# A change to a kernel

A Trainium2 kernel in Tile for eight cores. Each change is traced through the code before it is run; then its result is given, and at the end why.

## The inputs

From the reference program:

~~~python
kernel_name = 'mk_seq_preln_d1_jaxref_r8_ccb9d7'
~~~

The reference program's inputs, by name, type and shape, before any split over the cores:

~~~text
L0_attn_x: bfloat16 [4, 256, 256]
L0_attn_wq: bfloat16 [2048, 256]
L0_attn_wk: bfloat16 [512, 256]
L0_attn_wv: bfloat16 [512, 256]
L0_attn_wo: bfloat16 [256, 2048]
L0_ffn_W1: bfloat16 [1024, 256]
L0_ffn_W2: bfloat16 [256, 1024]
L0_ffn_W3: bfloat16 [1024, 256]
~~~

## The kernel

This version passes the check below.

~~~python
import itertools
import numpy as np
import ml_dtypes
import concourse.bass as bass
from concourse import mybir
from concourse.libnrt import PhysicalAddress
from concourse.replica_groups import get_dma_mask_from_physical, logical_to_physical_core_id
BF = mybir.dt.bfloat16
F32 = mybir.dt.float32
AF = mybir.ActivationFunctionType
ALU = mybir.AluOpType
def input_shard_spec():
    g = ("core_b", "hbm")
    every = ("core_a", "core_b", "hbm")
    return {
        "L0_attn_x": ("core_a", None, None),
        "L0_attn_wq": (g, None),
        "L0_attn_wk": (g, None),
        "L0_attn_wv": (g, None),
        "L0_attn_wo": (None, g),
        "L0_ffn_W1": (every, None),
        "L0_ffn_W2": (every, None),
        "L0_ffn_W3": (every, None),
    }
def _hadamard(n):
    h = np.ones((1, 1), np.float32)
    while h.shape[0] < n:
        h = np.block([[h, h], [h, -h]])
    return h
def _constants():
    bf = ml_dtypes.bfloat16
    c = {}
    pos = np.arange(256, dtype=np.float64)
    inv = 1.0 / 10000.0 ** (np.arange(0, 128, 2, dtype=np.float64) / 128)
    ang = np.concatenate([inv, inv])[:, None] * pos[None, :]
    c["trig"] = np.concatenate([np.cos(ang), np.sin(ang)], axis=1)
    h8 = _hadamard(8)
    mix = np.zeros((32, 4, 2, 8, 32), np.float32)
    for g in range(2):
        for al in range(4):
            for a in range(8):
                mix[:, al, g, a, :] = h8[a, 2 * al + g] * np.eye(32) / 32.0
    fold = np.zeros((128, 144), np.float32)
    for r in range(8):
        for p in range(16):
            for twice in range(2):
                fold[16 * r + p, 64 * twice + 32 * (r // 4) + p + 16] = 1.0
    c["late"] = np.concatenate([mix.reshape(128, 512), _hadamard(128), fold, fold / 4.0], axis=1)
    diff = pos[None, :] - pos[:128, None]
    masks = np.zeros((8, 128, 1024), np.float64)
    for core in range(8):
        for h in range(4):
            lam = 2.0 ** (-8.0 * (4 * (core % 4) + h + 1) / 16)
            masks[core, :, 256 * h:256 * h + 256] = np.where(diff >= 0, np.exp(-lam * np.maximum(diff, 0)), 0.0)
    c["mask"] = masks
    return {k: np.ascontiguousarray(v).astype(bf) for k, v in c.items()}
def kernel(tc, ins, outs):
    nc = tc.nc
    consts = {k: nc.inline_tensor(v, name="kc_" + k) for k, v in _constants().items()}
    pid = nc.sync.partition_id()
    groups = [list(range(8))]
    x_in = ins["L0_attn_x"]
    out_rows = outs[0].rearrange("b s d -> (b s) d")
    with (
        tc.sbuf_pool(name="sb", bufs=1) as sb,
        tc.psum_pool(name="ps", bufs=1) as ps,
    ):
        def S(shape, dt, name):
            return sb.tile(shape, dt, name=name)
        ring = itertools.cycle(range(6))
        def P(shape, dt, name, bank=None):
            bank = next(ring) if bank is None else bank
            return ps.tile(shape, dt, name=name, tag=f"bank{bank}", bufs=1)
        x_sb = [S([128, 2, 256], BF, f"x_sb{b}") for b in range(2)]
        xp = [S([128, 2, 256], BF, f"xp{b}") for b in range(2)]
        part = [S([128, 2, 256], BF, f"part{b}") for b in range(2)]
        parts = [S([128, 2, 256], BF, f"parts{b}") for b in range(2)]
        fino = [S([128, 128], BF, f"fino{b}") for b in range(2)]
        fin = [[S([128, 2, 256], BF, f"fin{b}{pair}") for pair in range(2)] for b in range(2)]
        ident_t = S([128, 128], BF, "ident")
        ident = ident_t[:]
        trig_t = S([128, 2, 256], BF, "trig")
        trig = trig_t[:]
        late = S([128, 928], BF, "late")
        mix = late[:, 0:512].rearrange("p (g c) -> p g c", g=2)
        had = late[:, 512:640]
        fold = late[:, 640:784]
        fold4 = late[:, 784:928]
        core_t = S([128, 1024], BF, "core_t")
        mask = core_t[:].rearrange("p (h c) -> p h c", h=4)
        wq = S([128, 4, 256], BF, "wq")
        wk = S([128, 256], BF, "wk")
        wv = S([128, 256], BF, "wv")
        wo = S([128, 2, 512], BF, "wo")
        w1 = S([128, 256], BF, "w1")
        w3 = S([128, 256], BF, "w3")
        w2 = S([128, 2, 128], BF, "w2")
        agi = S([128, 512], BF, "agi")
        ag = S([128, 8, 512], BF, "ag")
        ag2 = S([128, 8, 256], BF, "ag2")
        hid = [S([128, 8, 64], BF, f"hid{b}") for b in range(2)]
        xc2 = [S([128, 256], BF, f"xc2{b}") for b in range(2)]
        dg = [S([128, 64], BF, f"dg{b}") for b in range(2)]
        agi2 = S([128, 256], BF, "agi2")
        half = S([128, 4], F32, "half")
        warm = S([128, 128], BF, "warm")
        wqT = S([128, 2, 4, 128], BF, "wqT")
        wkT = S([128, 2, 128], BF, "wkT")
        wvT = S([128, 2, 128], BF, "wvT")
        woT = S([128, 4, 256], BF, "woT")
        xnT = S([128, 2, 512], BF, "xnT")
        ET = mybir.EngineType
        with (
            tc.collective(
                replica_groups=groups, shared_outs=[t[:] for t in (ag, ag2, *xp, *parts, *fin[0], *fin[1])], sems=9
            ) as cc,
            tc.manual_schedule(engines={ET.PE, ET.Activation, ET.DVE, ET.Pool, ET.SP}),
        ):
            sems = iter(cc.sems)
            def send(dst, src, **kw):
                sem = next(sems)
                inc = cc.remote_dma_broadcast_einops(dst, src, remote_sem=sem, **kw)
                cc.wait_inc(sem, inc, acquire=[dst])
            pending = {}
            def send_piece(key, dsts, piece, src, last, **kw):
                if key not in pending:
                    pending[key] = [next(sems), 0]
                pending[key][1] += cc.remote_dma_broadcast_einops(piece, src, remote_sem=pending[key][0], **kw)
                if last:
                    cc.wait_inc(*pending[key], acquire=[d[:] for d in dsts])
            nc.vector.memset(warm[:], 0.0)
            for b in range(2):
                nc.vector.memset(xc2[b][64:128], 0.0)
                nc.vector.memset(dg[b][64:128], 0.0)
            nc.vector.memset(wk[:, 0:1], 0.0)
            nc.vector.memset(half[:], -0.5)
            for t in (*fin[0], *fin[1]):
                nc.vector.memset(t[:], 0.0)
            nc.sync.dma_start(out=x_sb[0][:], in_=x_in[0].rearrange("(h p) d -> p h d", p=128))
            nc.scalar.dma_start(out=wk[:], in_=ins["L0_attn_wk"][:, :])
            nc.scalar.preload_act_table_set("silu_and_others")
            wq_in = ins["L0_attn_wq"].rearrange("(h e) d -> e h d", e=128)
            for hp in range(2):
                nc.sync.dma_start(out=wq[:, 2 * hp:2 * hp + 2], in_=wq_in[:, 2 * hp:2 * hp + 2])
            nc.sync.dma_start(out=x_sb[1][:], in_=x_in[1].rearrange("(h p) d -> p h d", p=128))
            nc.sync.dma_start(out=wv[:], in_=ins["L0_attn_wv"][:, :])
            for c in range(2):
                nc.sync.dma_start(out=trig_t[:, c], in_=consts["trig"][:, 256 * c:256 * c + 256])
            my_mask = consts["mask"][bass.ds(pid, 1)].rearrange("o p c -> (o p) c")
            for c in (slice(0, 512), slice(512, 1024)):
                nc.sync.dma_start(out=core_t[:, c], in_=my_mask[:, c])
            nc.gpsimd.memset(ident, 1.0)
            nc.gpsimd.affine_select(
                out=ident, in_=ident, pattern=[[-1, 128]], compare_op=ALU.is_equal, fill=0.0, base=0,
                channel_multiplier=1,
            )
            nc.gpsimd.dma_start(out=w1[:], in_=ins["L0_ffn_W1"][:, :])
            nc.gpsimd.dma_start(out=w3[:], in_=ins["L0_ffn_W3"][:, :])
            nc.gpsimd.dma_start(
                out=w2[:], in_=ins["L0_ffn_W2"].rearrange("d (a g p) -> (d a) g p", g=2, p=128)
            )
            nc.gpsimd.dma_start(out=late[:], in_=consts["late"][:, :])
            for k in range(2):
                nc.sync.dma_start(out=wo[:, k], in_=ins["L0_attn_wo"][128 * k:128 * k + 128, :])
            spin_t = P([128, 512], F32, "spin", bank=6)
            def spin(n, cols=128):
                for _ in range(n):
                    nc.tensor.matmul(spin_t[:, 0:cols], warm[:], warm[:, 0:cols], start=True, stop=True)
            mv_t = S([128, 4, 2], F32, "mv")
            ve_t, rs_t, rsq_t = [S([128, 4], F32, n) for n in ("ve", "rs", "rsq")]
            ln = []
            for b in range(2):
                two = slice(2 * b, 2 * b + 2)
                ln.append(dict(
                    st=S([128, 2, 6], F32, f"st{b}"), mv=mv_t[:, two], rs=rs_t[:, two], rs2=rsq_t[:, two],
                    xn=S([128, 2, 256], BF, f"xn{b}"), nm=S([128, 1], F32, f"nm{b}"),
                ))
            def ln1_stats(b, hs=(0, 1)):
                t = ln[b]
                for h in hs:
                    nc.vector.bn_stats(out=t["st"][:, h, :], in_=x_sb[b][:, h, :])
            def ln1_aggr(b, h):
                t = ln[b]
                nc.vector.bn_aggr(out=t["mv"][:, h, :], in_=t["st"][:, h, :])
            def ln1_mean(b):
                junk = S([128, 256], BF, f"junk{b}")
                nc.scalar.activation(
                    junk[:], x_sb[b][:, 1, :], AF.Identity, scale=-1.0 / 256, accum_out=ln[b]["nm"][:]
                )
            def ln1_scales():
                nc.gpsimd.tensor_scalar(out=ve_t[:], in0=mv_t[:, :, 1], scalar1=1e-5, scalar2=None, op0=ALU.add)
                nc.gpsimd.tensor_tensor(out=rs_t[:], in0=ve_t[:], in1=half[:], op=ALU.pow)
                nc.gpsimd.tensor_tensor(out=rsq_t[:], in0=rs_t[:], in1=rs_t[:], op=ALU.mult)
            def ln1_center(b):
                t = ln[b]
                nc.vector.tensor_scalar(
                    out=t["xn"][:, 0, :], in0=x_sb[b][:, 0, :], scalar1=t["mv"][:, 0, 0:1], scalar2=None,
                    op0=ALU.subtract,
                )
                mean, op = (t["nm"][:], ALU.add) if b == 0 else (t["mv"][:, 1, 0:1], ALU.subtract)
                nc.vector.tensor_scalar(
                    out=t["xn"][:, 1, :], in0=x_sb[b][:, 1, :], scalar1=mean, scalar2=None, op0=op
                )
            def x_transpose(b, pX):
                for h in range(2):
                    for dh in range(2):
                        nc.tensor.transpose(
                            pX[dh][:, 128 * h:128 * h + 128], ln[b]["xn"][:, h, 128 * dh:128 * dh + 128], ident
                        )
            kr = [S([128, 2, 256], BF, f"kr{b}") for b in range(2)]
            qr = [S([128, 2, 4, 256], BF, f"qr{b}") for b in range(2)]
            kk = [S([128, 2, 256], BF, f"kk{b}") for b in range(2)]
            qq = [S([128, 4, 256], BF, f"qq{b}") for b in range(2)]
            v = [S([128, 2, 128], BF, f"v{b}") for b in range(2)]
            def proj_k(b):
                pk = P([128, 256], F32, f"pk{b}")
                for dh in range(2):
                    nc.tensor.matmul(
                        pk[:], wkT[:, dh], xnT[:, dh, 256 * b:256 * b + 256], start=dh == 0, stop=dh == 1
                    )
                nc.scalar.copy(kk[b][:, 0], pk[:])
                nc.scalar.copy(kk[b][0:64, 1], pk[64:128])
                nc.scalar.mul(kk[b][64:128, 1], pk[0:64], -1.0)
            def proj_q(b, hp):
                proj_q_out(b, hp, proj_q_mm(b, hp))
            def proj_q_mm(b, hp):
                pq = P([128, 2, 256], F32, f"pq{b}{hp}")
                for u in range(2):
                    for dh in range(2):
                        nc.tensor.matmul(
                            pq[:, u], wqT[:, dh, 2 * hp + u], xnT[:, dh, 256 * b:256 * b + 256],
                            start=dh == 0, stop=dh == 1,
                        )
                return pq
            def proj_q_out(b, hp, pq):
                nc.scalar.copy(qq[b][:, 2 * hp:2 * hp + 2], pq[:])
            def proj_v(b):
                pv = P([128, 2, 128], F32, f"pv{b}")
                for jt in range(2):
                    for dh in range(2):
                        c = 256 * b + 128 * jt
                        nc.tensor.matmul(
                            pv[:, jt], xnT[:, dh, c:c + 128], wvT[:, dh], start=dh == 0, stop=dh == 1
                        )
                return pv
            def proj_v_out(b, pv):
                for jt in range(2):
                    nc.scalar.mul(v[b][:, jt], pv[:, jt], ln[b]["rs2"][:, jt:jt + 1])
            kcs = [[S([128, 2, 256], BF, f"k{n}{b}") for n in "cs"] for b in range(2)]
            def rope_k(b):
                kc, ks = kcs[b]
                for m in range(2):
                    for n in range(2):
                        nc.vector.tensor_tensor(out=kcs[b][n][:, m], in0=kk[b][:, m], in1=trig[:, n], op=ALU.mult)
                nc.vector.tensor_tensor(out=kr[b][:, 0], in0=kc[:, 0], in1=ks[:, 1], op=ALU.subtract)
                nc.vector.tensor_tensor(out=kr[b][:, 1], in0=kc[:, 1], in1=ks[:, 0], op=ALU.add)
            def rope_q(b, hp, n, eng):
                u = slice(2 * hp, 2 * hp + 2)
                eng.tensor_tensor(
                    out=qr[b][:, n, u], in0=qq[b][:, u], in1=trig[:, n:n + 1, :].to_broadcast([128, 2, 256]),
                    op=ALU.mult,
                )
            p0 = [S([128, 4, 256], BF, f"p0{b}") for b in range(2)]
            p1 = [S([128, 4, 128], BF, f"p1{b}") for b in range(2)]
            oT = [S([128, 4, 256], BF, f"oT{b}") for b in range(2)]
            s0 = {}
            def scores_mm(b, hp, bank=None, ns=(0, 1)):
                u = slice(2 * hp, 2 * hp + 2)
                if 0 in ns:
                    s0[b, hp] = P([128, 2, 256], F32, f"s0{b}{hp}", bank=bank)
                for n in ns:
                    nc.tensor.matmul(s0[b, hp][:], kr[b][:, n, 0:128], qr[b][:, n, u], start=n == 0, stop=n == 1)
            def scores_mask(b, hp):
                u = slice(2 * hp, 2 * hp + 2)
                nc.vector.tensor_tensor(out=p0[b][:, u], in0=s0[b, hp][:], in1=mask[:, u], op=ALU.mult)
            def scores_late(b):
                s1 = P([128, 4, 128], F32, f"s1{b}")
                for n in range(2):
                    nc.tensor.matmul(
                        s1[:], kr[b][:, n, 128:256], qr[b][:, n, :, 128:256], start=n == 0, stop=n == 1
                    )
                if b == 0:
                    s1c = S([128, 4, 128], BF, f"s1c{b}")
                    nc.scalar.copy(s1c[:], s1[:])
                    return lambda: nc.gpsimd.tensor_tensor(out=p1[b][:], in0=s1c[:], in1=mask[:, :, 0:128], op=ALU.mult)
                else:
                    for u in (slice(0, 2), slice(2, 4)):
                        nc.vector.tensor_tensor(out=p1[b][:, u], in0=s1[:, u], in1=mask[:, u, 0:128], op=ALU.mult)
            po = {}
            def values_a(b, hps=(0, 1)):
                for hp in hps:
                    po[b, hp] = P([128, 2, 256], F32, f"po{b}{hp}")
                    nc.tensor.matmul(
                        po[b, hp][:], v[b][:, 0], p0[b][:, 2 * hp:2 * hp + 2], start=True, stop=False
                    )
            def values_b(b, hps=(0, 1)):
                for hp in hps:
                    nc.tensor.matmul(
                        po[b, hp][:, :, 128:256], v[b][:, 1], p1[b][:, 2 * hp:2 * hp + 2], start=False, stop=True
                    )
            def values_out(b):
                if b == 0:
                    for h in range(4):
                        nc.scalar.copy(oT[b][:, h], po[b, h // 2][:, h % 2])
                else:
                    nc.scalar.copy(oT[b][:, 0:2], po[b, 0][:])
                    nc.vector.tensor_copy(oT[b][:, 2:4], po[b, 1][:])
            py = {}
            def out_proj_mm(b, t, hs):
                n = 1 + t
                for c in range(n):
                    cols = slice(256 // n * c, 256 // n * (c + 1))
                    if 0 in hs:
                        py[b, t, c] = P([128, 256 // n], F32, f"py{b}{t}{c}")
                    for h in hs:
                        nc.tensor.matmul(
                            py[b, t, c][:], oT[b][:, h, 128 * t:128 * t + 128], woT[:, h, cols],
                            start=h == 0, stop=h == 3,
                        )
            def out_proj(b, t, hs=range(4)):
                out_proj_mm(b, t, hs)
                rs = ln[b]["rs"][:, t:t + 1]
                if t == 0:
                    nc.vector.tensor_scalar(out=part[b][:, t], in0=py[b, t, 0][:], scalar1=rs, scalar2=None, op0=ALU.mult)
                else:
                    nc.vector.tensor_scalar(
                        out=part[b][:, t, 0:128], in0=py[b, t, 0][:], scalar1=rs, scalar2=None, op0=ALU.mult
                    )
                    nc.scalar.mul(part[b][:, t, 128:256], py[b, t, 1][:], rs)
            def exchange(b, t):
                send(parts[b][:, t], part[b][:, t], rearrange="R (S p) f -> S (R p) f")
            w2v = ag2[:].rearrange("p r (a d) -> p r a d", a=8)
            xcT = [S([128, 2, 64], BF, f"xcT{b}") for b in range(2)]
            xn2T = [S([128, 2, 64], BF, f"xn2T{b}") for b in range(2)]
            px = [None, None]
            gates = {}
            def fold_x(b):
                px[b] = P([128, 256], F32, f"px{b}", bank=tail["px"][b])
                for t in range(2):
                    nc.tensor.matmul(
                        px[b][:], fold4[:, 16 - 16 * t:144 - 16 * t], xp[b][:, t], start=t == 0, stop=False
                    )
            def fold_in(b):
                for t in range(2):
                    nc.tensor.matmul(
                        px[b][:], fold[:, 16 - 16 * t:144 - 16 * t], parts[b][:, t], start=False, stop=t == 1
                    )
            ln2_t = []
            for b in range(2):
                ln2_t.append((
                    S([128, 6], F32, f"st2{b}"), S([128, 2], F32, f"mv2{b}"), S([128, 1], F32, f"rv2{b}"),
                    xc2[b], dg[b],
                ))
            def ln2_stats(b):
                nc.vector.bn_stats(out=ln2_t[b][0][:], in_=px[b][:])
            def ln2_aggr(b):
                nc.vector.bn_aggr(out=ln2_t[b][1][:], in_=ln2_t[b][0][:])
            rs2 = [S([128, 1], F32, f"rs2{b}") for b in range(2)]
            def ln2_root(b):
                _, mv2, rv2, _, _ = ln2_t[b]
                nc.vector.tensor_scalar(out=rv2[:], in0=mv2[:, 1:2], scalar1=1e-5, scalar2=None, op0=ALU.add)
                nc.gpsimd.tensor_tensor(out=rs2[b][:], in0=rv2[:], in1=half[:, 0:1], op=ALU.pow)
            def ln2_center(b):
                _, mv2, _, xc2, _ = ln2_t[b]
                nc.scalar.activation(xc2[0:64], px[b][0:64], AF.Identity, bias=mv2[0:64, 0:1], scale=-1.0)
            def ln2_diag(b):
                nc.vector.tensor_scalar(
                    out=dg[b][0:64], in0=ident[0:64, 0:64], scalar1=rs2[b][0:64], scalar2=None, op0=ALU.mult
                )
            def ln2_turn(b, plain):
                xc2, dg = ln2_t[b][3:5]
                key = "pC" if plain else "pN"
                if key not in gates:
                    gates[key] = P([128, 2, 2, 64], F32, key, bank=tail[key])
                pN = gates[key][:, b]
                for dh in range(2):
                    nc.tensor.matmul(
                        pN[:, dh], xc2[:, 128 * dh:128 * dh + 128], ident[:, 0:64] if plain else dg[:],
                        start=True, stop=True,
                    )
            def ln2_turned(b, plain):
                dst, src = (xcT if plain else xn2T)[b][:], gates["pC" if plain else "pN"][:, b]
                if plain:
                    nc.scalar.mul(dst, src, -1.0)
                else:
                    nc.vector.tensor_scalar(out=dst, in0=src, scalar1=-1.0, scalar2=None, op0=ALU.mult)
            def ffn_up(b, n, some=range(8)):
                src = (xn2T, xcT)[n][b]
                width = 4 if b or n else 8
                for a in some:
                    if a % width == 0:
                        pg = P([128, width, 64], F32, f"pg{b}{n}{a}", bank=tail["pg"][b][n][a // width])
                        for lo in range(0, width, 4):
                            gates[b, n, a + lo] = pg[:, lo:lo + 4]
                    for dh in range(2):
                        c = 256 * n + 128 * dh
                        nc.tensor.matmul(
                            gates[b, n, a // 4 * 4][:, a % 4], ag[:, a, c:c + 128], src[:, dh],
                            start=dh == 0, stop=dh == 1,
                        )
            sg = [S([128, 8, 64], BF, f"sg{b}") for b in range(2)]
            def ffn_silu(b, lo, hi):
                nc.scalar.activation(sg[b][:, lo:hi], gates[b, 0, lo], AF.Silu)
            lin = [S([128, 8, 64], BF, f"lin{b}") for b in range(2)]
            def ffn_lin(b, lo, copy):
                copy(lin[b][:, lo:lo + 4], gates[b, 1, lo])
            def ffn_mix(b, lo, hi):
                nc.vector.tensor_tensor(
                    out=hid[b][:, lo:hi], in0=sg[b][:, lo:hi], in1=lin[b][:, lo:hi], op=ALU.mult
                )
            xr = [S([128, 128], F32, f"xr{b}") for b in range(2)]
            def keep_x(b):
                for c in range(2):
                    some = slice(64 * c, 64 * c + 64)
                    nc.scalar.copy(xr[b][some], px[b][some, 128 * c:128 * c + 128])
            pf = {}
            def ffn_down(b):
                pf[b] = P([128, 4, 32], F32, f"pf{b}", bank=tail["pf"][b])
                for a in range(8):
                    for c in range(2):
                        nc.tensor.matmul(
                            pf[b][64 * c:64 * c + 64], hid[b][:, a], w2v[:, 4 * c:4 * c + 4, a, :],
                            start=a == 0, stop=a == 7,
                        )
            def ffn_out(b):
                nc.vector.scalar_tensor_tensor(
                    out=fino[b][:], in0=pf[b][:].rearrange("p r d -> p (r d)"), scalar=rs2[b][:], in1=xr[b][:],
                    op0=ALU.mult, op1=ALU.add,
                )
            def gather():
                recv = [next(sems) for _ in range(2)]
                for arm in tc.SwitchCoreId([ET.Pool], n=128):
                    rank = arm.logical % 8
                    to = PhysicalAddress.from_phys(
                        logical_to_physical_core_id(arm.logical - rank, arm.node_id_4), node_id=arm.node_id_4
                    )
                    mask = get_dma_mask_from_physical(arm.pa.phys, to.phys)
                    lanes = [1 << k for k in range(16) if mask >> k & 1]
                    for b in range(2):
                        moves = []
                        for c in range(2):
                            for pair in range(2):
                                for t in range(2):
                                    p = 64 * c + 32 * pair + 16 * t
                                    dst = fin[b][pair][16 * rank:16 * rank + 16, t, 128 * c:128 * c + 128]
                                    moves.append(bass.RemoteDMATransfer(
                                        dma_engine_mask=lanes[len(moves)], srcs=[fino[b][p:p + 16]],
                                        dsts=[bass.Dst(dst, rid=to.rid, pnc=to.pnc, write_sem=recv[b].sem)],
                                    ))
                        cc.remote_dma_fused(moves)
                    for b in range(2):
                        if rank == 0:
                            cc.wait_inc(recv[b], 64, acquire=[t[:] for t in fin[b]])
            def store(b):
                for pair in range(2):
                    base = 512 * pair + 256 * b
                    queue = nc.scalar if b == 0 and pair == 1 else nc.sync
                    queue.dma_start(
                        out=out_rows[base:base + 256].rearrange("(h p) d -> p h d", p=128), in_=fin[b][pair][:]
                    )
            spin(21)
            ln1_mean(0)
            ln1_stats(0, [0])
            ln1_aggr(0, 0)
            ln1_center(0)
            pK = P([128, 2, 128], BF, "pK")
            pT = [P([128, 2, 2, 128], BF, f"pT{hp}") for hp in range(2)]
            def turn_wq(hp):
                for dh in range(2):
                    for u in range(2):
                        nc.tensor.transpose(
                            pT[hp][:, dh, u, :], wq[:, 2 * hp + u, 128 * dh:128 * dh + 128], ident
                        )
            turn_wq(0)
            for dh in range(2):
                nc.tensor.transpose(pK[:, dh, :], wk[:, 128 * dh:128 * dh + 128], ident)
            nc.scalar.copy(wkT[:], pK[:])
            pX = [P([128, 256], BF, f"pX0{dh}") for dh in range(2)]
            x_transpose(0, pX)
            ln1_stats(0, [1])
            ln1_stats(1, [0])
            ln1_aggr(0, 1)
            nc.scalar.copy(xnT[:, 0, 0:256], pX[0][:])
            nc.vector.tensor_copy(xnT[:, 1, 0:256], pX[1][:])
            nc.scalar.copy(wqT[:, :, 0:2], pT[0][:])
            ln1_stats(1, [1])
            turn_wq(1)
            nc.scalar.copy(wqT[:, 0, 2:4], pT[1][:, 0])
            proj_k(0)
            ln1_aggr(1, 0)
            ln1_aggr(1, 1)
            ln1_center(1)
            pq00 = proj_q_mm(0, 0)
            pX1 = P([128, 2, 256], BF, "pX1")
            x_transpose(1, [pX1[:, 0], pX1[:, 1]])
            nc.scalar.copy(xnT[:, :, 256:512], pX1[:])
            nc.vector.tensor_copy(wqT[:, 1, 2:4], pT[1][:, 1])
            pVW = P([128, 6, 128], BF, "pVW", bank=7)
            def turn_ffn(w, at):
                for dh in range(2):
                    nc.tensor.transpose(pVW[:, at + dh], w[:, 128 * dh:128 * dh + 128], ident)
            turn_ffn(wv, 0)
            proj_q_out(0, 0, pq00)
            proj_q(0, 1)
            turn_ffn(w1, 2)
            turn_ffn(w3, 4)
            proj_k(1)
            proj_q(1, 0)
            proj_q(1, 1)
            ln1_scales()
            for b in range(2):
                send_piece(
                    "x", xp, xp[b][:], x_sb[b][:], b == 1, rearrange="R (S p) t f -> S (R p) t f"
                )
            rope_k(0)
            rope_q(0, 0, 0, nc.vector)
            rope_q(0, 0, 1, nc.vector)
            rope_q(0, 1, 0, nc.vector)
            rope_q(0, 1, 1, nc.gpsimd)
            scores_mm(0, 0)
            nc.scalar.copy(wvT[:], pVW[:, 0:2])
            pO = P([128, 4, 2, 128], BF, "pO", bank=6)
            for h in range(4):
                for k in range(2):
                    nc.tensor.transpose(pO[:, h, k], wo[:, k, 128 * h:128 * h + 128], ident)
            nc.scalar.copy(agi[:], pVW[:, 2:6].rearrange("p a c -> p (a c)"))
            scores_mm(0, 1)
            rope_k(1)
            rope_q(1, 0, 0, nc.vector)
            rope_q(1, 1, 0, nc.vector)
            scores_mask(0, 0)
            rope_q(1, 0, 1, nc.gpsimd)
            late0_mask = scores_late(0)
            pv0 = proj_v(0)
            rope_q(1, 1, 1, nc.gpsimd)
            scores_mm(1, 0)
            pv1 = proj_v(1)
            send(ag[:], agi[:], repeat="R p f -> S p R f")
            late0_mask()
            proj_v_out(0, pv0)
            scores_mask(0, 1)
            scores_mm(1, 1, bank=7, ns=[0])
            values_a(0, [0])
            scores_mm(1, 1, ns=[1])
            proj_v_out(1, pv1)
            scores_mask(1, 0)
            scores_mask(1, 1)
            scores_late(1)
            values_a(0, [1])
            nc.scalar.copy(woT[:, 0:2], pO[:, 0:2].rearrange("p h k c -> p h (k c)"))
            nc.scalar.copy(woT[:, 2:4], pO[:, 2:4].rearrange("p h k c -> p h (k c)"))
            values_b(0)
            values_out(0)
            values_a(1)
            values_b(1, [0])
            out_proj_mm(0, 0, [0])
            values_b(1, [1])
            values_out(1)
            y = [next(ring) for _ in range(6)]
            tail = dict(
                px=[y[0], y[1]], pN=y[2], pC=7, pg=[[[y[3]], [y[4], 6]], [[y[4], y[0]], [y[5], 6]]], pf=[7, y[2]],
            )
            out_proj(0, 0, [1, 2, 3])
            exchange(0, 0)
            out_proj(0, 1)
            exchange(0, 1)
            out_proj(1, 0)
            exchange(1, 0)
            out_proj(1, 1)
            exchange(1, 1)
            fold_x(0)
            fold_in(0)
            ln2_stats(0)
            ln2_aggr(0)
            pM = P([128, 256], F32, "pM", bank=7)
            for g in range(2):
                nc.tensor.matmul(pM[:], w2[:, g], mix[:, g], start=g == 0, stop=g == 1)
            wm = S([128, 256], BF, "wm")
            nc.scalar.copy(wm[:], pM[:])
            ln2_center(0)
            ln2_root(0)
            fold_x(1)
            fold_in(1)
            ln2_stats(1)
            pH = P([128, 256], F32, "pH", bank=6)
            nc.tensor.matmul(pH[:], had, wm[:], start=True, stop=True)
            nc.scalar.copy(agi2[:], pH[:])
            send(ag2[:], agi2[:], repeat="R p f -> S p R f")
            ln2_turn(0, True)
            ln2_turned(0, True)
            ln2_diag(0)
            ln2_aggr(1)
            ln2_turn(0, False)
            ln2_root(1)
            ln2_center(1)
            ln2_turned(0, False)
            keep_x(0)
            ffn_up(0, 1)
            ln2_turn(1, True)
            ffn_up(0, 0, range(7))
            ln2_diag(1)
            ln2_turned(1, True)
            ffn_lin(0, 0, nc.scalar.copy)
            ffn_lin(0, 4, nc.vector.tensor_copy)
            ln2_turn(1, False)
            ffn_up(0, 0, range(7, 8))
            ln2_turned(1, False)
            for lo in (0, 4):
                ffn_silu(0, lo, lo + 4)
                ffn_mix(0, lo, lo + 4)
            ffn_up(1, 1)
            ffn_lin(1, 0, nc.scalar.copy)
            ffn_lin(1, 4, nc.vector.tensor_copy)
            ffn_up(1, 0)
            ffn_silu(1, 0, 4)
            ffn_silu(1, 4, 8)
            keep_x(1)
            ffn_down(0)
            ffn_mix(1, 0, 4)
            ffn_mix(1, 4, 8)
            ffn_out(0)
            ffn_down(1)
            ffn_out(1)
            gather()
            store(0)
            store(1)
~~~

## The check

Each version is built for the chip and then run in the instruction-level simulator with its race detector on. The run must end, and the outputs must be finite and agree with the reference within bounds. A version can fail by a data race, a semaphore race, a deadlock, NaN or inf, wrong values, a read of memory that it has not written, or a refusal by the build. The simulator fills memory that was never written with NaN and refuses most reads of bytes that still belong to an earlier tile. Tile gives a tile its slot at its first write; tiles of one tag take their slots in the order in which the code first writes them, while other ready work may be reordered; a deadlock over slots is found when the kernel is built.

## Change 1, to the kernel above

~~~diff
--- before.py
+++ after.py
@@ -134,8 +134,6 @@
                 nc.vector.memset(dg[b][64:128], 0.0)
             nc.vector.memset(wk[:, 0:1], 0.0)
             nc.vector.memset(half[:], -0.5)
-            for t in (*fin[0], *fin[1]):
-                nc.vector.memset(t[:], 0.0)
             nc.sync.dma_start(out=x_sb[0][:], in_=x_in[0].rearrange("(h p) d -> p h d", p=128))
             nc.scalar.dma_start(out=wk[:], in_=ins["L0_attn_wk"][:, :])
             nc.scalar.preload_act_table_set("silu_and_others")
@@ -160,6 +158,10 @@
                 out=w2[:], in_=ins["L0_ffn_W2"].rearrange("d (a g p) -> (d a) g p", g=2, p=128)
             )
             nc.gpsimd.dma_start(out=late[:], in_=consts["late"][:, :])
+            def clear(b, pair):
+                nc.gpsimd.memset(fin[b][pair][:], 0.0)
+            clear(0, 0)
+            clear(0, 1)
             for k in range(2):
                 nc.sync.dma_start(out=wo[:, k], in_=ins["L0_attn_wo"][128 * k:128 * k + 128, :])
             spin_t = P([128, 512], F32, "spin", bank=6)
@@ -508,6 +510,7 @@
             proj_q(1, 0)
             proj_q(1, 1)
             ln1_scales()
+            clear(1, 1)
             for b in range(2):
                 send_piece(
                     "x", xp, xp[b][:], x_sb[b][:], b == 1, rearrange="R (S p) t f -> S (R p) t f"
@@ -537,6 +540,7 @@
             pv1 = proj_v(1)
             send(ag[:], agi[:], repeat="R p f -> S p R f")
             late0_mask()
+            clear(1, 0)
             proj_v_out(0, pv0)
             scores_mask(0, 1)
             scores_mm(1, 1, bank=7, ns=[0])
~~~

### Trace

1. The diff, in order.
- Hunk 1 removes four DVE memsets of `fin[b][pair]`, each [128, 2, 256] BF.
- Hunk 2 defines `clear(b, pair)` as a Pool memset of the same tile to 0.0 and calls it for (0,0) and (0,1), after the Pool DMA of `late`.
- Hunk 3 calls `clear(1, 1)` between `ln1_scales()` and the two "x" sends.
- Hunk 4 calls `clear(1, 0)` after `late0_mask()`. No PSUM bank, pool tag, shape or `sems` count changes.

2. Coverage. The old loop zeroed fin00, fin01, fin10 and fin11. The new calls are (0,0), (0,1), (1,1) and (1,0), so all four are cleared once. Each memset covers the whole `t[:]`, 128 partitions by 512 elements. `store(b)` reads the whole `fin[b][pair]` on every core, and only rank 0 receives data, so the other seven ranks depend on these zeros. No byte is left unwritten.

3. Legality. The target is SBUF, BF, with constant 0.0, on Pool. The Trainium skill's GPSIMD page lists memset among that engine's operations; its ban concerns PSUM only. `fin` is created before `clear` is defined, and `clear` takes its indices as arguments, so no late binding of a loop variable occurs. The operand is fine.

4. Waits lost with the removed block. The DVE memsets gave nothing to other instructions except the order on `fin`. `half` and `wk[:, 0:1]` keep their own memsets. `ln1_scales` still reads `half` after its DVE write, across engines, with a dependency that Tile tracks.

5. Local order of `fin`. Is the memset before the local `store`? On each core the store reads `fin[b][pair]`, which Pool wrote; the tracked RAW dependency supplies a wait. On rank 0, `cc.wait_inc(recv[b], 64, acquire=...)` also sits between. The count is 8 moves per sender and 8 senders, 64 transfers per b, unchanged. That point closes by the tracked dependency.

6. Remote order. Can a peer's write reach rank 0's `fin` before or during rank 0's memset? A peer writes in `gather()` after `ffn_out`, which needs `ffn_down`, which reads `ag2`. Each peer's `ag2` includes the block from rank 0, sent by `send(ag2[:], agi2[:], ...)`. It also needs `parts`, with rank 0's blocks from `exchange`. So a peer's gather follows several sends of rank 0.

7. Now each clear against those sends. clear(0,0) and clear(0,1) precede `ln1_scales` on Pool; its `rs_t` feeds `out_proj` into `part`, then `exchange`. clear(1,1) precedes `rope_q(0, 1, 1, nc.gpsimd)`, whose `qr` feeds scores and so `part`. For these three, a later Pool result stands in the data chain before the exchange.

8. clear(1,0) is tighter. It comes after `late0_mask()`, and the next Pool compute is `ln2_root(0)`, whose `rs2` feeds `ln2_diag(0)`, not rank 0's `agi2`. What remains is the queue. The sends carry no engine name in the printed lines; `gather` runs its remote DMAs under `SwitchCoreId([ET.Pool])`, which suggests the same queue. Pool is in `manual_schedule`, so clear(1,0) keeps its place before all four exchanges and the ag2 send.

9. Is queue order enough? The Trainium skill calls the GPSIMD queue strict FIFO, per Q7 core, yet warns that consecutive Pool instructions are not a barrier between the cores. A descriptor-writing core could run ahead of a core still zeroing its 16 partitions. In time the gap is wide: the exchange waits for value products, output projection and evacuation, and the peer then still runs folding, norm, both FFN stages and mixing. The question is whether the race detector counts Pool order before a send as an ordering edge; the printed lines do not show that, nor how `tc.collective` signals readiness of `shared_outs`.

10. Neighbours and deadlock. clear(1,0) lies between the ag send with `late0_mask` and the exchanges. The memset waits on nothing from peers and touches no tile with a shared slot, so no cycle is added. It only delays later Pool work. `p1[0]` is written before it, so `values_b(0)` is not held up.

11. Values. No clear stands after `gather`, so received rows are never overwritten in the forecast order, and the constants match the old ones.

12. Weighing. Coverage, legality and deadlock close. The riskiest new access is the memset of `fin[1][0]` on rank 0 against peers' writes; Pool's fixed order ahead of rank 0's exchanges and ag2 send, on which every peer's `fino` depends, closes it if that order counts. A data race there is the only live alternative. The forecast is a pass, with that reservation.

Verdict before the run: it passes the check (chance of passing: 69 in 100).

### Result

The version failed with a data race.

~~~text
concourse.bass_interp.WorkerRaceCondition: Worker process crashed during simulation: 1 (exit code 1)
Worker 1 raised bass_rust.RaceCondition: Multi-core race on fin10_114: prior op issued by core 0, current op issued by core 4 (detected on core 0)
WRITE(fin10_114) without proper synchronization with prior op WRITE(fin10_114) which is core 0 Pool instruction #22, but this WRITE is only synchronized with core 0 Pool instructions through #21.
Prior Instruction I-401 :  PL Memset out=[dt.bfloat16@fin10_114_set:[[512, 128], [1, 512]]] mode=Const constant=0  update:S[Pool_88]++1 layer=timed_kernel
Current Instruction I-656 :  PL RemoteDMAHostgenTriggerAnt wait:S[DVE_88]>=67 out=[dt.bfloat16@fin10_114_set+32768:[[512, 16], [1, 128]], dt.bfloat16@fin10_114_set+33024:[[512, 16], [1, 128]], dt.bfloat16@fin11_115_set+32768:[[512, 16], [1, 128]], dt.bfloat16@fin11_115_set+33024:[[512, 16], [1, 128]], dt.bfloat16@fin10_114_set+32896:[[512, 16], [1, 128]], dt.bfloat16@fin10_114_set+33152:[[512, 16], [1, 128]], dt.bfloat16@fin11_115_set+32896:[[512, 16], [1, 128]], dt.bfloat16@fin11_115_set+33152:[[512, 16], [1, 128]]] in=[dt.bfloat16@fino1_111_set:[[128, 16], [1, 128]], dt.bfloat16@fino1_111_se [cut]
~~~

## Trying a fix

Steps 8 and 9 found it: `fin10_114` is `fin[1][0]`, prior Pool #22 is `clear(1, 0)`, and core 4's `gather` write is ordered only through core 0's #21, likely `late0_mask()`. A repair must put the memset before that result, which every peer's `parts` needs.

~~~diff
--- before.py
+++ after.py
@@ -540,6 +540,6 @@
             pv1 = proj_v(1)
             send(ag[:], agi[:], repeat="R p f -> S p R f")
+            clear(1, 0)
             late0_mask()
-            clear(1, 0)
             proj_v_out(0, pv0)
             scores_mask(0, 1)
~~~

`clear(1, 0)` now precedes `late0_mask()` on Pool. Its `p1[0]` feeds `values_b(0)`, `oT[0]`, `part[0]` and the exchanges, so a peer's `fino[1]` follows the memset. The other three clears already precede Pool results in that chain. Counts, slots and space are unchanged. The remaining risk is that #21 is some other instruction, which would leave the memset beyond the ordered ones; the data path makes that unlikely. Chance of passing: 93 in 100.

The patched version passed the check.

The pass confirms that `clear(1, 0)` ahead of `late0_mask()` gives the order that was missing; it does not prove which instruction was #21, which the try marks as likely (the patched version was not run on a chip). The patch cures the fault and keeps all four clears on Pool; the mask product now queues behind one memset. "must put the memset before that result" is too strong: the kernel's DVE memsets also pass.

## Why change 1 failed

The rule comes from the message: a remote write must be synchronized with the completion of the receiving core's own earlier write. Here peers can learn of that completion through data that core 0 sends after waiting for the memset itself or for a result ordered behind it; after `clear(1, 0)` no such wait stood before the exchanges or the `ag2` send. Before the change the DVE memsets stood at the head of the DVE's work, and later DVE results, such as `part`, carried their completion into the exchanges.

On a chip only the checker objects as far as the printed code shows: the peers' writes follow core 0's exchanges and both feed-forward stages, long after the memset.

The trace in hindsight. Step 8 found the right place, saying that the next Pool compute feeds `rs2` and "not rank 0's `agi2`", but then rested on "What remains is the queue." Step 9 asked whether issue order on Pool counts as an edge, and step 12 forecast a pass without an answer. The test of step 7, applied to the fourth clear, decides it: no Pool result after `clear(1, 0)` enters `part` or `agi2`. The patched version makes that clear meet the test, with `p1[0]` as the later result.

Step 5's "64 transfers per b" is right as a count of transfers, with the announced 64 matching. Step 7 holds for the three earlier clears, which the patched version keeps. Step 9's wide gap in time is no ordering for the detector.

To carry over. When the initialisation of a buffer that peers write is moved, look for a wait on the memset itself, or on a later result of the same engine, before a send on which each peer's write depends; issue order ahead of that send does not show that the memset has completed.
